# A change to a kernel

A Trainium2 kernel in Tile for eight cores. Each change is traced through the code before it is run; then its result is given, and at the end why.

## The inputs

From the reference program:

~~~python
kernel_name = 'mk_prb_d2_jaxref_r8_4bf721'
~~~

The reference program's inputs, by name, type and shape, before any split over the cores:

~~~text
L0_attn_x: bfloat16 [2, 1024, 512]
L0_attn_Wqkv: bfloat16 [512, 384]
L0_attn_bqkv: bfloat16 [384]
L0_attn_Wo: bfloat16 [128, 512]
L0_attn_bo: bfloat16 [512]
L0_ffn_W_res: bfloat16 [16, 512]
L0_ffn_W_pre: bfloat16 [4, 512]
L0_ffn_W_post: bfloat16 [4, 512]
L0_ffn_H_res_base: bfloat16 [4, 4]
L0_ffn_H_pre_base: bfloat16 [4]
L0_ffn_H_post_base: bfloat16 [4]
L0_ffn_gate: bfloat16 [1]
L0_ffn_W_branch: bfloat16 [128, 128]
L1_attn_Wq: bfloat16 [4096, 512]
L1_attn_Wk_down: bfloat16 [256, 512]
L1_attn_Wv_down: bfloat16 [256, 512]
L1_attn_Wk_up: bfloat16 [1024, 256]
L1_attn_Wv_up: bfloat16 [1024, 256]
L1_attn_Wo: bfloat16 [512, 4096]
L1_ffn_weight: bfloat16 [512, 512]
L1_ffn_lora_A: bfloat16 [8, 512, 16]
L1_ffn_lora_B: bfloat16 [8, 16, 512]
L1_ffn_gw1: bfloat16 [32, 512]
L1_ffn_gb1: bfloat16 [32]
L1_ffn_ln_gamma: bfloat16 [32]
L1_ffn_ln_beta: bfloat16 [32]
L1_ffn_gw2: bfloat16 [8, 32]
L1_ffn_gb2: bfloat16 [8]
~~~

## The kernel

This version passes the check below. Parts that the changes do not touch are left out, as marked.

~~~python
import ml_dtypes
import numpy as np
import concourse.bass as bass
from concourse import mybir
AL = mybir.AluOpType
AF = mybir.ActivationFunctionType
X = mybir.AxisListType.X
F32 = mybir.dt.float32
F16 = mybir.dt.float16
BF = mybir.dt.bfloat16
G8 = [list(range(8))]
ALL = ("core_a", "core_b", "hbm")
OUT_GROUPS = [(0, (7, 6, 5, 4)), (0, (3, 2, 1, 0)), (1, (7, 6, 5, 4)), (1, (3, 2)), (1, (1, 0))]
def input_shard_spec():
    return {
        "L0_attn_x": (None, ALL, None),
        "L1_attn_Wq": (ALL, None),
        "L1_attn_Wk_up": (ALL, None),
        "L1_attn_Wv_up": (ALL, None),
        "L1_attn_Wo": (None, ALL),
    }
def kernel(tc, ins, outs):
    nc = tc.nc
    V, A, G, PE, SP = nc.vector, nc.scalar, nc.gpsimd, nc.tensor, nc.sync
    out = outs[0]
    pid = SP.partition_id()
    eye = np.eye(128, dtype=np.float32)
    c_eye = nc.inline_tensor(eye, name="c_eye")
    c_idh = nc.inline_tensor(eye.astype(np.float16), name="c_idh")
    c_idb = nc.inline_tensor(eye.astype(ml_dtypes.bfloat16), name="c_idb")
    c_mask = nc.inline_tensor(np.triu(np.full((128, 128), -1e30, np.float32), 1).astype(ml_dtypes.bfloat16), name="c_mask")
    c_sel = nc.inline_tensor(np.repeat(np.eye(8, dtype=np.float32)[:, None, :], 128, axis=1), name="c_sel")
    with tc.tile_pool(name="w", bufs=1) as wp, tc.tile_pool(name="wk", bufs=2) as wk, \
            tc.tile_pool(name="ps", bufs=1, space=bass.MemoryType.PSUM) as ps:
        def psS(shape, dt, name):
            return ps.tile(shape, dt, name=name, tag="S", bufs=2)
        def psT(shape, dt, name):
            return ps.tile(shape, dt, name=name, tag="T", bufs=2)
        def psO(shape, dt, name):
            return ps.tile(shape, dt, name=name, tag="O", bufs=1)
        def psR(shape, dt, name):
            return ps.tile(shape, dt, name=name, tag="R", bufs=1)
        xt = wp.tile([128, 2, 512], BF, name="xt")
        idb = wp.tile([128, 128], BF, name="idb")
        idh = wp.tile([128, 128], F16, name="idh")
        w24 = wp.tile([24, 512], BF, name="w24")
        b24 = wp.tile([128, 24], BF, name="b24")
        SP.dma_start(out=xt[:, 0, :], in_=ins["L0_attn_x"][0, :, :])
        A.dma_start(out=idb[:], in_=c_idb[:, :])
        SP.dma_start(out=xt[:, 1, :], in_=ins["L0_attn_x"][1, :, :])
        G.dma_start(out=w24[0:16, :], in_=ins["L0_ffn_W_res"][:, :])
# ... lines 52 to 55 left out
        SP.dma_start(out=b24[:, 20:24], in_=ins["L0_ffn_H_post_base"][:].partition_broadcast(128))
        SP.dma_start(out=idh[:], in_=c_idh[:, :])
        wqkv = wp.tile([128, 4, 384], BF, name="wqkv")
        SP.dma_start(out=wqkv[:], in_=ins["L0_attn_Wqkv"][:, :].rearrange("(c p) n -> p c n", p=128))
        bqkv = wp.tile([128, 3], BF, name="bqkv")
        SP.dma_start(out=bqkv[:], in_=ins["L0_attn_bqkv"][:].rearrange("(t p) -> p t", p=128))
        gate = wp.tile([128, 1], BF, name="gate")
        SP.dma_start(out=gate[:], in_=ins["L0_ffn_gate"][:].partition_broadcast(128))
        wbr = wp.tile([128, 128], BF, name="wbr")
        SP.dma_start(out=wbr[:], in_=ins["L0_ffn_W_branch"][:, :])
        wo0 = wp.tile([128, 512], BF, name="wo0")
        SP.dma_start(out=wo0[:], in_=ins["L0_attn_Wo"][:, :])
        bo0 = wp.tile([1, 512], BF, name="bo0")
        SP.dma_start(out=bo0[:], in_=ins["L0_attn_bo"][:].unsqueeze(0))
        ident = wp.tile([128, 128], F32, name="ident")
        SP.dma_start(out=ident[:], in_=c_eye[:, :])
        nat = wp.tile([128, 16, 512], BF, name="nat", tag="big1")
# ... lines 73 to 76 left out
        wkun = wp.tile([128, 256], BF, name="wkun")
        SP.dma_start(out=wkun[:], in_=ins["L1_attn_Wk_up"][:, :])
        wvun = wp.tile([128, 256], BF, name="wvun")
# ... lines 80 to 82 left out
        loA = wp.tile([128, 4, 8, 16], BF, name="loA")
        for cb in range(4):
            SP.dma_start(out=loA[:, cb, :, :], in_=ins["L1_ffn_lora_A"][:, cb * 128:(cb + 1) * 128, :].rearrange("e p r -> p e r"))
        loB = wp.tile([128, 512], BF, name="loB")
        SP.dma_start(out=loB[:], in_=ins["L1_ffn_lora_B"][:, :, :].rearrange("e r o -> (e r) o"))
        gw1n = wp.tile([32, 512], BF, name="gw1n")
        SP.dma_start(out=gw1n[:], in_=ins["L1_ffn_gw1"][:, :])
        gw2n = wp.tile([8, 32], BF, name="gw2n")
        SP.dma_start(out=gw2n[:], in_=ins["L1_ffn_gw2"][:, :])
        gv = wp.tile([128, 3, 32], BF, name="gv")
        for k, nm in enumerate(("gb1", "ln_gamma", "ln_beta")):
            SP.dma_start(out=gv[:, k, :], in_=ins["L1_ffn_" + nm][:].partition_broadcast(128))
        gb2 = wp.tile([128, 8], BF, name="gb2")
        SP.dma_start(out=gb2[:], in_=ins["L1_ffn_gb2"][:].partition_broadcast(128))
        maskb = wp.tile([128, 128], BF, name="maskb")
        SP.dma_start(out=maskb[:], in_=c_mask[:, :])
        sel = wp.tile([128, 8], F32, name="sel")
        SP.dma_start(out=sel[:], in_=c_sel[bass.ds(pid, 1), :, :].rearrange("o p e -> (o p) e"))
        mhalf = wp.tile([128, 4], F32, name="mhalf")
        G.memset(mhalf[:], -0.5)
        mone = wp.tile([128, 1], F32, name="mone")
        G.memset(mone[:], -1.0)
        oneb = wp.tile([128, 128], BF, name="oneb")
        G.memset(oneb[:], 1.0)
        warm = wp.tile([128, 1], F32, name="warm")
        A.activation(out=warm[:], in_=mone[:], func=AF.Exp)
        Rk = [wp.tile([128, 2, 4, 5], F32, name="Rk%d" % k) for k in range(2)]
        Uk = [wp.tile([128, 2, 4, 5], F32, name="Uk%d" % k) for k in range(2)]
        Sk = [wp.tile([128, 2, 4, 5], F32, name="Sk%d" % k) for k in range(2)]
# ... lines 112 to 114 left out
        w24T = wp.tile([128, 4, 24], BF, name="w24T")
        ptw = psT([128, 4, 24], BF, "ptw")
        for cb in range(4):
            PE.transpose(out=ptw[:, cb, :], in_=w24[:, cb * 128:(cb + 1) * 128], identity=idb[:24, :24])
        A.copy(out=w24T[:], in_=ptw[:])
        xbT = wp.tile([128, 4, 2, 128], BF, name="xbT")
        for b in range(2):
            pt = psS([128, 4, 128], BF, "pt")
            for cb in range(4):
                PE.transpose(out=pt[:, cb, :], in_=xt[:, b, cb * 128:(cb + 1) * 128], identity=idb[:])
            A.copy(out=xbT[:, :, b, :], in_=pt[:])
        lps = psR([128, 3, 24], F32, "lps")
        for cb in range(4):
            PE.matmul(lps[:, 2, :], lhsT=oneb[:], rhs=w24T[:, cb, :], start=(cb == 0), stop=(cb == 3))
        w1s = wp.tile([128, 24], F32, name="w1s")
        A.copy(out=w1s[:], in_=lps[:, 2, :])
# ... lines 131 to 133 left out
        st0 = wp.tile([128, 2, 6], F32, name="st0")
        mv0 = wp.tile([128, 2, 2], F32, name="mv0")
# ... lines 136 to 138 left out
        ve0 = wp.tile([128, 2, 2], F32, name="ve0")
        rq0 = wp.tile([128, 2, 2], F32, name="rq0")
        nm0 = wp.tile([128, 2], F32, name="nm0")
        EPSR = 1.1920929e-07
        V.tensor_scalar(out=ve0[:, 0, :], in0=mv0[:, :, 1], scalar1=1.0 + EPSR, scalar2=EPSR * 1e-5, op0=AL.mult, op1=AL.add)
        V.tensor_scalar(out=ve0[:, 1, :], in0=mv0[:, :, 1], scalar1=1e-5, scalar2=None, op0=AL.add)
        V.tensor_scalar(out=nm0[:], in0=mv0[:, :, 0], scalar1=-1.0, scalar2=None, op0=AL.mult)
        for k in range(2):
            G.tensor_tensor(out=rq0[:, k, :], in0=ve0[:, k, :], in1=mhalf[:, 0:2], op=AL.pow)
        lc = wp.tile([128, 2, 24], F32, name="lc")
        lg = wp.tile([128, 2, 24], F32, name="lg")
# ... lines 150 to 153 left out
        rm = wp.tile([128, 2, 4], F32, name="rm")
        V.tensor_reduce(out=rm[:], in_=lg[:, :, 0:16].rearrange("p b (i j) -> p b i j", i=4), axis=X, op=AL.max)
        Zc = wp.tile([128, 2, 4, 4], F32, name="Zc")
        V.tensor_tensor(out=Zc[:], in0=lg[:, :, 0:16].rearrange("p b (i j) -> p b i j", i=4),
                        in1=rm[:].unsqueeze(3).to_broadcast([128, 2, 4, 4]), op=AL.subtract)
        cm = wp.tile([128, 2, 4], F32, name="cm")
        V.tensor_reduce(out=cm[:], in_=Zc[:].rearrange("p b i j -> p b j i"), axis=X, op=AL.max)
        Zd = wp.tile([128, 2, 4, 4], F32, name="Zd")
        V.tensor_tensor(out=Zd[:], in0=Zc[:], in1=cm[:].unsqueeze(2).to_broadcast([128, 2, 4, 4]), op=AL.subtract)
        Zr = [wp.tile([128, 2, 4, 4], F32, name="Zr%d" % k) for k in range(2)]
        V.tensor_scalar(out=Zr[0][:], in0=Zd[:], scalar1=-6.0, scalar2=None, op0=AL.max)
        ZT = Zr[0][:].rearrange("p b i j -> p b j i")
        V.tensor_tensor(out=Zd[:, :, :, 0:3], in0=Zr[0][:, :, :, 0:3], in1=Zr[0][:, :, :, 1:4], op=AL.subtract)
        V.tensor_tensor(out=Zr[1][:, :, :, 0:3], in0=ZT[:, :, :, 0:3], in1=ZT[:, :, :, 1:4], op=AL.subtract)
        for b in range(2):
            A.activation(out=Uk[0][:, b, :, 0:4], in_=cm[:, b, :].unsqueeze(1).to_broadcast([128, 4, 4]), func=AF.Exp, scale=10.0)
        A.activation(out=Rk[0][:, :, :, 4], in_=Zr[0][:, :, :, 3], func=AF.Exp, scale=10.0)
        A.activation(out=Rk[0][:, :, :, 1:4], in_=Zd[:, :, :, 0:3], func=AF.Exp, scale=10.0)
        A.activation(out=Rk[1][:, :, :, 4], in_=ZT[:, :, :, 3], func=AF.Exp, scale=10.0)
        sk_ready = A.activation(out=Rk[1][:, :, :, 1:4], in_=Zr[1][:, :, :, 0:3], func=AF.Exp, scale=10.0)
        KT = wp.tile([128, 2, 4, 4], F32, name="KT")
        A.activation(out=KT[:], in_=ZT, func=AF.Exp, scale=10.0)
        gsig = wp.tile([128, 1], F32, name="gsig")
        g1 = wp.tile([128, 1], F32, name="g1")
        Pk = wp.tile([128, 2, 4, 4], F32, name="Pk")
        Pg = wp.tile([128, 2, 4, 4], F32, name="Pg")
        def half(k):
            for b in range(2):
                V.tensor_tensor_scan(out=Sk[k][:, b, :, :].rearrange("p r m -> p (r m)"), data0=Rk[k][:, b, :, :].rearrange("p r m -> p (r m)"),
                                     data1=Uk[k][:, b, :, :].rearrange("p r m -> p (r m)"), initial=0.0, op0=AL.mult, op1=AL.add)
            for b in range(2):
                V.reciprocal(out=Uk[1 - k][:, b, :, 0:4], in_=Sk[k][:, b, :, 4].unsqueeze(1).to_broadcast([128, 4, 4]))
# ... lines 186 to 189 left out
        xh = wp.tile([128, 2, 512], F16, name="xh")
        nmr0 = wp.tile([128, 2], F32, name="nmr0")
        G.tensor_tensor(out=nmr0[:], in0=nm0[:], in1=rq0[:, 1, :], op=AL.mult)
        xhT = wp.tile([128, 4, 2, 128], F16, name="xhT")
# ... lines 194 to 200 left out
        ge = wp.tile([128, 1], F32, name="ge")
        gneg = wp.tile([128, 1], F32, name="gneg")
        gab = wp.tile([128, 2], F32, name="gab")
        G.tensor_scalar(out=gab[:, 0:1], in0=gate[:], scalar1=0.0, scalar2=None, op0=AL.min)
        G.tensor_scalar(out=ge[:], in0=gate[:], scalar1=-1.0, scalar2=None, op0=AL.mult)
        G.tensor_scalar(out=gneg[:], in0=ge[:], scalar1=0.0, scalar2=None, op0=AL.min)
        G.tensor_tensor(out=gab[:, 1:2], in0=gab[:, 0:1], in1=gneg[:], op=AL.add)
        gex = wp.tile([128, 3], F32, name="gex")
        A.activation(out=gex[:, 0:2], in_=gab[:], func=AF.Exp)
        G.tensor_scalar(out=gex[:, 1:2], in0=gex[:, 1:2], scalar1=1.0, scalar2=None, op0=AL.add)
        A.activation(out=gex[:, 2:3], in_=gneg[:], func=AF.Exp)
        G.tensor_tensor(out=gex[:, 1:2], in0=gex[:, 1:2], in1=mone[:], op=AL.pow)
        G.tensor_tensor(out=gsig[:], in0=gex[:, 0:1], in1=gex[:, 1:2], op=AL.mult)
        G.tensor_tensor(out=g1[:], in0=gex[:, 2:3], in1=gex[:, 1:2], op=AL.mult)
        hl = lg[:, :, 16:24].rearrange("p b (k n) -> p b k n", k=2)
        hx = wp.tile([128, 2, 2], F32, name="hx")
        V.tensor_reduce(out=hx[:], in_=hl, axis=X, op=AL.max)
        hd = wp.tile([128, 2, 2, 4], F32, name="hd")
        G.tensor_tensor(out=hd[:], in0=hl, in1=hx[:].unsqueeze(3).to_broadcast([128, 2, 2, 4]), op=AL.subtract)
        he = wp.tile([128, 2, 2, 4], F32, name="he")
        A.activation(out=he[:], in_=hd[:], func=AF.Exp)
        hs = wp.tile([128, 2, 2, 2], F32, name="hs")
        G.tensor_tensor(out=hs[:], in0=he[:, :, :, 0:2], in1=he[:, :, :, 2:4], op=AL.add)
        G.tensor_tensor(out=hs[:, :, :, 0], in0=hs[:, :, :, 0], in1=hs[:, :, :, 1], op=AL.add)
        G.tensor_tensor(out=hs[:, :, :, 1], in0=hs[:, :, :, 0], in1=mone[:].unsqueeze(2).to_broadcast([128, 2, 2]), op=AL.pow)
        hp = wp.tile([128, 2, 2, 4], F32, name="hp")
        G.tensor_tensor(out=hp[:], in0=he[:], in1=hs[:, :, :, 1].unsqueeze(3).to_broadcast([128, 2, 2, 4]), op=AL.mult)
        bq = wp.tile([128, 3], F32, name="bq")
        G.tensor_copy(out=bq[:], in_=bqkv[:])
        kv = wp.tile([128, 2, 2, 128], F16, name="kv")
        q0 = wp.tile([128, 2, 128], F16, name="q0")
        for which, dst in ((0, q0[:]), (1, kv[:, 0, :, :])):
            pq = psT([128, 2, 128], F32, "pq")
            for cb in range(4):
                PE.matmul(pq[:], lhsT=wqkv[:, cb, which * 128:(which + 1) * 128], rhs=xhT[:, cb, :, :],
                          start=(cb == 0), stop=(cb == 3))
            A.activation(out=dst, in_=pq[:], func=AF.Identity, bias=bq[:, which:which + 1])
        for b in range(2):
            pq = psT([128, 128], F32, "pq")
            for cb in range(4):
                PE.matmul(pq[:], lhsT=xhT[:, cb, b, :], rhs=wqkv[:, cb, 256:384], start=(cb == 0), stop=(cb == 3))
            A.copy(out=kv[:, 1, b, :], in_=pq[:])
        kvg = wp.tile([128, 8, 2, 2, 128], F16, name="kvg")
        with tc.collective(replica_groups=G8, shared_outs=[kvg[:]], sems=1) as cx:
            inc = cx.remote_dma_broadcast_einops(kvg[:].rearrange("p r a b t -> p r (a b t)"),
                                                 kv[:].rearrange("p a b t -> p (a b t)"),
                                                 remote_sem=cx.sems[0], repeat="R p f -> S p R f")
            cx.wait_inc(cx.sems[0], inc, acquire=[kvg[:]])
        isq = float(1.0 / np.sqrt(128.0))
        x1p = psS([128, 2, 512], F32, "x1p")
        dgp = wp.tile([128, 2, 2, 4, 128], F16, name="dgp")
        dgg = wp.tile([128, 128], F16, name="dgg")
        G.tensor_tensor(out=dgg[:], in0=idh[:], in1=g1[:].to_broadcast([128, 128]), op=AL.mult)
        for b in range(2):
            for k in range(2):
                G.tensor_tensor(out=dgp[:, b, k, :, :], in0=idh[:].unsqueeze(1).to_broadcast([128, 4, 128]),
                                in1=hp[:, b, k, :].unsqueeze(2).to_broadcast([128, 4, 128]), op=AL.mult)
        for b in range(2):
            PE.matmul(x1p[:, b, :], lhsT=idb[:], rhs=xt[:, b, :], start=True, stop=False)
            PE.matmul(x1p[:, b, :], lhsT=oneb[0:1, :], rhs=bo0[:], start=False, stop=False)
            PE.matmul(x1p[:, b, :], lhsT=dgg[:], rhs=xh[:, b, :], start=False, stop=False)
        for b in range(2):
            s0 = psS([128, 1024], F32, "S")
            for hh in range(2):
                PE.matmul(s0[:, hh * 512:(hh + 1) * 512], lhsT=q0[:, b, :], rhs=kvg[:, hh * 4:hh * 4 + 4, 0, b, :],
                          start=True, stop=True)
            nm = wk.tile([128, 1], F32, name="nm0")
            V.tensor_reduce(out=nm[:], in_=s0[:], axis=X, op=AL.max, negate=True)
            nms = wk.tile([128, 1], F32, name="nms0")
            G.tensor_scalar(out=nms[:], in0=nm[:], scalar1=isq, scalar2=None, op0=AL.mult)
            p0 = wk.tile([128, 1024], F16, name="p0")
            l0 = wk.tile([128, 1], F32, name="l0")
            A.activation(out=p0[:], in_=s0[:], func=AF.Exp, scale=isq, bias=nms[:], accum_out=l0[:])
            li = wk.tile([128, 1], F32, name="li0")
            G.tensor_tensor(out=li[:], in0=l0[:], in1=mone[:], op=AL.pow)
            dg = wk.tile([128, 128], F16, name="dg0")
            G.tensor_tensor(out=dg[:], in0=idh[:], in1=li[:].to_broadcast([128, 128]), op=AL.mult)
            o0 = psO([128, 128], F32, "o0")
            for kt in range(8):
# ... lines 280 to 282 left out
                if kt % 4 == 3:
                    ppT = wk.tile([128, 4, 128], F16, name="ppT")
# ... lines 285 to 288 left out
            oT = wk.tile([128, 128], F16, name="oT0")
# ... lines 290 to 294 left out
            xpT = wk.tile([128, 128], F16, name="xpT")
# ... lines 296 to 298 left out
            yb = wk.tile([128, 128], F16, name="yb")
# ... lines 300 to 302 left out
        wqT = wp.tile([128, 4, 4, 128], BF, name="wqT")
        woT = wp.tile([128, 4, 512], BF, name="woT")
        wdT = wp.tile([128, 4, 8, 2, 32], BF, name="wdT")
        wkuT = wp.tile([128, 2, 128], BF, name="wkuT")
        wvuT = wp.tile([128, 2, 128], BF, name="wvuT")
        wfT = wp.tile([128, 4, 512], BF, name="wfT")
        gw1T = wp.tile([128, 4, 32], F32, name="gw1T")
        gw2T = wp.tile([32, 8], F32, name="gw2T")
        def tr4(name):
            return psT([128, 4, 128], BF, "ptw")
        for kv_, src in ((0, wkdn), (1, wvdn)):
# ... lines 314 to 324 left out
        for jj in range(2):
            PE.transpose(out=p4[:, jj, :], in_=wkun[:, jj * 128:(jj + 1) * 128], identity=idb[:])
            PE.transpose(out=p4[:, 2 + jj, :], in_=wvun[:, jj * 128:(jj + 1) * 128], identity=idb[:])
        A.copy(out=wkuT[:], in_=p4[:, 0:2, :])
        A.copy(out=wvuT[:], in_=p4[:, 2:4, :])
        for ob in range(4):
            p4 = tr4("f")
            for cb in range(4):
                PE.transpose(out=p4[:, cb, :], in_=wfn[:, ob, cb * 128:(cb + 1) * 128], identity=idb[:])
            A.copy(out=wfT[:, :, ob * 128:(ob + 1) * 128], in_=p4[:])
        for ob in range(4):
            p4 = tr4("o")
            for h in range(4):
                PE.transpose(out=p4[:, h, :], in_=won[:, ob, h * 128:(h + 1) * 128], identity=idb[:])
            A.copy(out=woT[:, :, ob * 128:(ob + 1) * 128], in_=p4[:])
        p4 = psT([128, 4, 32], BF, "ptw")
        for cb in range(4):
            PE.transpose(out=p4[:, cb, :], in_=gw1n[:, cb * 128:(cb + 1) * 128], identity=idb[:32, :32])
        A.copy(out=gw1T[:], in_=p4[:])
        p4 = psT([32, 8], BF, "ptw")
        PE.transpose(out=p4[:], in_=gw2n[:], identity=idb[:8, :8])
        A.copy(out=gw2T[:], in_=p4[:])
        for b in range(2):
            V.scalar_tensor_tensor(out=Pk[:, b, :, :], in0=KT[:, b, :, :], scalar=gsig[:], in1=Uk[1][:, b, :, 0:4], op0=AL.mult, op1=AL.mult)
        for b in range(2):
            V.tensor_tensor(out=Pg[:, b, :, :], in0=Pk[:, b, :, :], in1=Uk[0][:, b, 0, 0:4].unsqueeze(2).to_broadcast([128, 4, 4]), op=AL.mult)
        x1 = wp.tile([128, 2, 512], F32, name="x1")
        dgr = wp.tile([128, 2, 4, 4, 128], F16, name="dgr", tag="big2")
        st = wp.tile([128, 2, 6], F32, name="ln1_st")
        mv = wp.tile([128, 2, 2], F32, name="ln1_mv")
        rs = wp.tile([128, 2], F32, name="ln1_rs")
        ve = wp.tile([128, 2], F32, name="ln1_ve")
        xn16 = wp.tile([128, 2, 512], F16, name="xn16")
        xn32 = wp.tile([128, 2, 512], F32, name="xn32")
        xnT16 = [wp.tile([128, 4, 128], F16, name="xnT16%d" % b) for b in range(2)]
        xnT32 = wp.tile([128, 2, 4, 128], F32, name="xnT32")
        xg = [wp.tile([128, 8, 4, 128], F16, name="xg%d" % b) for b in range(2)]
        latS = [wp.tile([128, 16, 4, 8], F16, name="latS%d" % b) for b in range(2)]
        LT = [wp.tile([128, 128, 4, 8], F16, name="LT%d" % b) for b in range(2)]
        cnt = wp.tile([128, 16], F32, name="cnt")
        cntg = wp.tile([128, 8, 16], F32, name="cntg")
        with tc.collective(replica_groups=G8, shared_outs=[xg[0][:], xg[1][:], LT[0][:], LT[1][:], cntg[:]], sems=5) as cx:
            def gather(k, dst, src, tile_):
                inc = cx.remote_dma_broadcast_einops(dst, src, remote_sem=cx.sems[k], repeat="R p f -> S p R f")
                cx.wait_inc(cx.sems[k], inc, acquire=[tile_])
            for b in range(2):
                for i in range(4):
                    for j in range(4):
                        k = i * 4 + j
                        if k % 4 == 2:
                            A.activation(out=dgr[:, b, i, j, :], in_=idh[:], func=AF.Copy, scale=Pg[:, b, j, i:i + 1])
                        elif k % 4 == 1:
                            G.tensor_tensor(out=dgr[:, b, i, j, :], in0=idh[:], in1=Pg[:, b, j, i:i + 1].to_broadcast([128, 128]), op=AL.mult)
                        else:
                            V.tensor_scalar(out=dgr[:, b, i, j, :], in0=idh[:], scalar1=Pg[:, b, j, i:i + 1], scalar2=None, op0=AL.mult)
                for i in range(4):
                    for j in range(4):
                        PE.matmul(x1p[:, b, i * 128:(i + 1) * 128], lhsT=dgr[:, b, i, j, :], rhs=xh[:, b, j * 128:(j + 1) * 128],
                                  start=False, stop=(i == 3 and j == 3))
                V.bn_stats(out=st[:, b, :], in_=x1p[:, b, :])
                V.bn_aggr(out=mv[:, b, :], in_=st[:, b, :])
                V.tensor_scalar(out=ve[:, b:b + 1], in0=mv[:, b, 1:2], scalar1=1e-5, scalar2=None, op0=AL.add)
                G.tensor_tensor(out=rs[:, b:b + 1], in0=ve[:, b:b + 1], in1=mhalf[:, 0:1], op=AL.pow)
            for b in range(2):
                V.tensor_scalar(out=xn16[:, b, :], in0=x1p[:, b, :], scalar1=mv[:, b, 0:1], scalar2=rs[:, b:b + 1],
                                op0=AL.subtract, op1=AL.mult)
                pt = psT([128, 4, 128], F16, "pt")
                for cb in range(4):
                    PE.transpose(out=pt[:, cb, :], in_=xn16[:, b, cb * 128:(cb + 1) * 128], identity=idh[:])
                A.copy(out=xnT16[b][:], in_=pt[:])
                gather(b, xg[b][:].rearrange("p r c t -> p r (c t)"), xnT16[b][:].rearrange("p c t -> p (c t)"), xg[b][:])
            for b in range(2):
# ... lines 397 to 416 left out
            oh = wp.tile([128, 2, 2, 8], F32, name="oh")
            tg = wp.tile([128, 2, 2], F32, name="tg")
# ... lines 419 to 422 left out
            hh = wp.tile([128, 2, 32], F32, name="hh")
            V.tensor_tensor(out=hh[:], in0=ph[:], in1=gv[:, 0, :].unsqueeze(1).to_broadcast([128, 2, 32]), op=AL.add)
            hst = wp.tile([128, 2, 6], F32, name="hst")
            hmv = wp.tile([128, 2, 2], F32, name="hmv")
            hrs = wp.tile([128, 2], F32, name="hrs")
# ... lines 428 to 441 left out
            hT = wp.tile([32, 2, 128], F32, name="hT")
# ... lines 443 to 446 left out
            gt = wp.tile([128, 2, 8], F32, name="gt")
            V.tensor_tensor(out=gt[:], in0=pg[:], in1=gb2[:].unsqueeze(1).to_broadcast([128, 2, 8]), op=AL.add)
            m8 = wp.tile([128, 2, 8], F32, name="m8")
            for b in range(2):
                V.max(out=m8[:, b, :], in_=gt[:, b, :])
            for b in range(2):
                V.tensor_tensor(out=oh[:, b, :, :], in0=gt[:, b, :].unsqueeze(1).to_broadcast([128, 2, 8]),
                                in1=m8[:, b, 0:2].unsqueeze(2).to_broadcast([128, 2, 8]), op=AL.is_equal)
            dm = wp.tile([128, 2], F32, name="dm")
            V.tensor_tensor(out=dm[:], in0=m8[:, :, 1], in1=m8[:, :, 0], op=AL.subtract)
            ed = wp.tile([128, 2], F32, name="ed")
            A.activation(out=ed[:], in_=dm[:], func=AF.Exp)
            V.tensor_scalar(out=dm[:], in0=ed[:], scalar1=1.0, scalar2=None, op0=AL.add)
            V.reciprocal(out=tg[:, :, 0], in_=dm[:])
            V.tensor_tensor(out=tg[:, :, 1], in0=tg[:, :, 0], in1=ed[:], op=AL.mult)
            ones = wp.tile([128, 128], F32, name="ones")
            G.memset(ones[:], 1.0)
            pc = psR([128, 16], F32, "ph")
            for b in range(2):
                PE.matmul(pc[:], lhsT=ones[:], rhs=oh[:, b, :, :].rearrange("p k e -> p (k e)"), start=(b == 0), stop=(b == 1))
            V.tensor_copy(out=cnt[:], in_=pc[:])
            gather(4, cntg[:], cnt[:], cntg[:])
        call = wp.tile([128, 16], F32, name="call")
        V.tensor_reduce(out=call[:], in_=cntg[:].rearrange("p r e -> p e r"), axis=X, op=AL.add)
        V.tensor_scalar(out=call[:], in0=call[:], scalar1=768.0, scalar2=0.0625, op0=AL.is_le, op1=AL.mult)
        resid = wp.tile([128, 2, 512], F32, name="resid")
        def ffn(b):
            wk0 = wk.tile([128, 2, 8], F32, name="wk0")
            for k in range(2):
                V.scalar_tensor_tensor(out=wk0[:, k, :], in0=oh[:, b, k, :], scalar=tg[:, b, k:k + 1],
                                       in1=call[:, k * 8:(k + 1) * 8], op0=AL.mult, op1=AL.mult)
            we = wk.tile([128, 8], F32, name="we")
            V.tensor_tensor(out=we[:], in0=wk0[:, 0, :], in1=wk0[:, 1, :], op=AL.add)
            pa = psR([128, 8, 16], F32, "pa")
            for cb in range(4):
                PE.matmul(pa[:], lhsT=xnT16[b][:, cb, :], rhs=loA[:, cb, :, :], start=(cb == 0), stop=(cb == 3))
            tm = wk.tile([128, 8, 16], F16, name="tm")
            V.tensor_tensor(out=tm[:], in0=pa[:], in1=we[:].unsqueeze(2).to_broadcast([128, 8, 16]), op=AL.mult)
            ptm = psT([128, 128], F16, "pt")
            PE.transpose(out=ptm[:], in_=tm[:].rearrange("p e r -> p (e r)"), identity=idh[:])
            tmT = wk.tile([128, 128], F16, name="tmT")
            A.copy(out=tmT[:], in_=ptm[:])
            pf = psR([128, 512], F32, "pa")
            for cb in range(4):
                PE.matmul(pf[:], lhsT=xnT16[b][:, cb, :], rhs=wfT[:, cb, :], start=(cb == 0), stop=False)
            PE.matmul(pf[:], lhsT=tmT[:], rhs=loB[:], start=False, stop=True)
            V.tensor_tensor(out=resid[:, b, :], in0=pf[:], in1=x1[:, b, :], op=AL.add)
        QT = wp.tile([128, 4, 2, 1024], F16, name="QT", tag="big1")
        KVt = wp.tile([128, 2, 2, 1024], F16, name="KVt", tag="big2")
        KTt = KVt[:, 0, :, :]
        Vt = KVt[:, 1, :, :].rearrange("p b (h d) -> p b h d", h=8)
        def project_q(b, hf, h):
            pq = psT([128, 512], F32, "pp")
            for cb in range(4):
                PE.matmul(pq[:], lhsT=wqT[:, cb, h, :], rhs=xg[b][:, hf * 4:hf * 4 + 4, cb, :], start=(cb == 0), stop=(cb == 3))
            A.activation(out=QT[:, h, b, hf * 512:(hf + 1) * 512], in_=pq[:], func=AF.Copy, scale=isq)
        def project_k(b, hf):
            pk = psT([128, 512], F32, "pp")
            for jj in range(2):
                PE.matmul(pk[:], lhsT=wkuT[:, jj, :], rhs=LT[b][:, :, jj, hf * 4:hf * 4 + 4].rearrange("p a h -> p h a"),
                          start=(jj == 0), stop=(jj == 1))
            V.tensor_copy(out=KTt[:, b, hf * 512:(hf + 1) * 512], in_=pk[:])
        def project_v(b, hf):
            pv = psT([128, 4, 128], F32, "pp")
            for h4 in range(4):
                for jj in range(2):
                    PE.matmul(pv[:, h4, :], lhsT=LT[b][:, :, 2 + jj, hf * 4 + h4], rhs=wvuT[:, jj, :], start=(jj == 0), stop=(jj == 1))
            V.tensor_copy(out=Vt[:, b, hf * 4:hf * 4 + 4, :], in_=pv[:])
        def units(b):
            return [lambda hf=hf, h=h: project_q(b, hf, h) for hf in (1, 0) for h in range(4)] + \
                   [lambda hf=hf: project_k(b, hf) for hf in range(2)] + [lambda hf=hf: project_v(b, hf) for hf in range(2)]
        TILES = [(g, gi, b, t) for g, (b, tiles) in enumerate(OUT_GROUPS) for gi, t in enumerate(tiles)]
        state = {"ev": 0}
        parts = [wp.tile([128, len(tiles), 512], BF, name="part%d" % g) for g, (b, tiles) in enumerate(OUT_GROUPS)]
        Ps, dgs = {}, {}
        def scores(k):
            g, gi, b, t = TILES[k]
            n = (t + 1) * 128
            P = Ps[k] = wk.tile([128, 4, n], F16, name="P", tag="P")
            nmx = wk.tile([128, 4], F32, name="nmx")
            ls = wk.tile([128, 4], F32, name="ls")
            inv = wk.tile([128, 4], F32, name="inv")
            dg = dgs[k] = wk.tile([128, 4, 128], F16, name="dg")
            hstep = 1 if n > 512 else 2
            for h0 in range(0, 4, hstep):
                s = psS([128, 1024], F32, "S")
                for hx_ in range(hstep):
                    h = h0 + hx_
                    o = hx_ * 512
                    lq = QT[:, h, b, t * 128:(t + 1) * 128]
                    for c0 in range(0, n, 512):
                        c1 = min(n, c0 + 512)
                        last = c1 == n
                        PE.matmul(s[:, o + c0:o + c1], lhsT=lq, rhs=KTt[:, b, c0:c1], start=True, stop=not last)
                        if last:
                            PE.matmul(s[:, o + n - 128:o + n], lhsT=idb[:], rhs=maskb[:], start=False, stop=True)
                if hstep == 1:
                    V.tensor_reduce(out=nmx[:, h0:h0 + 1], in_=s[:, 0:n], axis=X, op=AL.max, negate=True)
                else:
                    V.tensor_reduce(out=nmx[:, h0:h0 + 2], in_=s[:].rearrange("p (a k) -> p a k", a=2)[:, :, 0:n],
                                    axis=X, op=AL.max, negate=True)
                for hx_ in range(hstep):
                    h = h0 + hx_
                    A.activation(out=P[:, h, :], in_=s[:, hx_ * 512:hx_ * 512 + n], func=AF.Exp, bias=nmx[:, h:h + 1],
                                 accum_out=ls[:, h:h + 1])
                V.reciprocal(out=inv[:, h0:h0 + hstep], in_=ls[:, h0:h0 + hstep])
                G.tensor_tensor(out=dg[:, h0:h0 + hstep, :], in0=idh[:].unsqueeze(1).to_broadcast([128, hstep, 128]),
                                in1=inv[:, h0:h0 + hstep].unsqueeze(2).to_broadcast([128, hstep, 128]), op=AL.mult)
        def values(k):
            g, gi, b, t = TILES[k]
            P, dg = Ps.pop(k), dgs.pop(k)
            po = psO([128, 512], F32, "po")
            for kt in range(t + 1):
                pp = psT([128, 512], F32, "pp")
                for h in range(4):
                    PE.matmul(pp[:, h * 128:(h + 1) * 128], lhsT=P[:, h, kt * 128:(kt + 1) * 128], rhs=dg[:, h, :], start=True, stop=True)
                PT = wk.tile([128, 512], F16, name="PT", bufs=4)
                state["ev"] += 1
                if state["ev"] % 2 == 0:
                    A.copy(out=PT[:], in_=pp[:])
                else:
                    V.tensor_copy(out=PT[:], in_=pp[:])
                PE.matmul(po[:], lhsT=Vt[:, b, kt, :], rhs=PT[:], start=(kt == 0), stop=(kt == t))
            OT = wk.tile([128, 4, 128], F16, name="OT")
            A.copy(out=OT[:].rearrange("p h q -> p (h q)"), in_=po[:])
            pr = psR([128, 512], F32, "pa")
            for h in range(4):
                PE.matmul(pr[:], lhsT=OT[:, h, :], rhs=woT[:, h, :], start=(h == 0), stop=(h == 3))
            V.scalar_tensor_tensor(out=parts[g][:, gi, :], in0=resid[:, b, :], scalar=sel[:, t:t + 1], in1=pr[:],
                                   op0=AL.mult, op1=AL.add)
        def emit(g):
            b, tiles = OUT_GROUPS[g]
            ng = len(tiles)
            part = parts[g]
            ro = wk.tile([16, ng * 512], BF, name="ro", tag="ro", bufs=1)
            fin = wk.tile([128, ng, 512], BF, name="fin", tag="fin", bufs=1)
            with tc.collective(replica_groups=G8, shared_ins=[part[:]], shared_outs=[ro[:], fin[:]], sems=2) as cx:
                inc = cx.remote_dma_broadcast_einops(ro[:], part[:].rearrange("p g n -> p (g n)"), remote_sem=cx.sems[0],
                                                     reduce="R (S h) n -> S h n", op=AL.add)
                cx.wait_inc(cx.sems[0], inc, acquire=[ro[:]])
                inc = cx.remote_dma_broadcast_einops(fin[:].rearrange("p g n -> p (g n)"), ro[:], remote_sem=cx.sems[1],
                                                     repeat="R h n -> S (R h) n")
                cx.wait_inc(cx.sems[1], inc, acquire=[fin[:]])
            for gi, t in enumerate(tiles):
                SP.dma_start(out=out[b, t * 128:(t + 1) * 128, :], in_=fin[:, gi, :])
        for u in units(0):
            u()
        fill = units(1)
        scores(0)
        ffn(0)
        for k in range(16):
            if k < 15:
                if k == 7:
                    while fill:
                        fill.pop(0)()
                scores(k + 1)
            for _ in range(2):
                if fill:
                    fill.pop(0)()
            if k == 4:
                ffn(1)
            values(k)
            if k == 15 or TILES[k + 1][0] != TILES[k][0]:
                emit(TILES[k][0])
~~~

## The check

Each version is built for the chip and then run in the instruction-level simulator with its race detector on. The run must end, and the outputs must be finite and agree with the reference within bounds. A version can fail by a data race, a semaphore race, a deadlock, NaN or inf, wrong values, a read of memory that it has not written, or a refusal by the build. The simulator fills memory that was never written with NaN and refuses most reads of bytes that still belong to an earlier tile. Tile gives a tile its slot at its first write; tiles of one tag take their slots in the order in which the code first writes them, while other ready work may be reordered; a deadlock over slots is found when the kernel is built.

## Change 1, to the kernel above

~~~diff
--- before.py
+++ after.py
@@ -28,7 +28,9 @@
     c_eye = nc.inline_tensor(eye, name="c_eye")
     c_idh = nc.inline_tensor(eye.astype(np.float16), name="c_idh")
     c_idb = nc.inline_tensor(eye.astype(ml_dtypes.bfloat16), name="c_idb")
-    c_mask = nc.inline_tensor(np.triu(np.full((128, 128), -1e30, np.float32), 1).astype(ml_dtypes.bfloat16), name="c_mask")
+    mask = np.zeros((128, 1024), np.float32)
+    mask[:, 896:] = np.triu(np.full((128, 128), -1e30, np.float32), 1)
+    c_mask = nc.inline_tensor(mask.astype(ml_dtypes.bfloat16), name="c_mask")
     c_sel = nc.inline_tensor(np.repeat(np.eye(8, dtype=np.float32)[:, None, :], 128, axis=1), name="c_sel")
     with tc.tile_pool(name="w", bufs=1) as wp, tc.tile_pool(name="wk", bufs=2) as wk, \
             tc.tile_pool(name="ps", bufs=1, space=bass.MemoryType.PSUM) as ps:
@@ -94,7 +96,7 @@
             SP.dma_start(out=gv[:, k, :], in_=ins["L1_ffn_" + nm][:].partition_broadcast(128))
         gb2 = wp.tile([128, 8], BF, name="gb2")
         SP.dma_start(out=gb2[:], in_=ins["L1_ffn_gb2"][:].partition_broadcast(128))
-        maskb = wp.tile([128, 128], BF, name="maskb")
+        maskb = wp.tile([128, 1024], BF, name="maskb")
         SP.dma_start(out=maskb[:], in_=c_mask[:, :])
         sel = wp.tile([128, 8], F32, name="sel")
         SP.dma_start(out=sel[:], in_=c_sel[bass.ds(pid, 1), :, :].rearrange("o p e -> (o p) e"))
@@ -240,7 +242,7 @@
             for cb in range(4):
                 PE.matmul(pq[:], lhsT=xhT[:, cb, b, :], rhs=wqkv[:, cb, 256:384], start=(cb == 0), stop=(cb == 3))
             A.copy(out=kv[:, 1, b, :], in_=pq[:])
-        kvg = wp.tile([128, 8, 2, 2, 128], F16, name="kvg")
+        kvg = wp.tile([128, 8, 2, 2, 128], F16, name="kvg", tag="big3")
         with tc.collective(replica_groups=G8, shared_outs=[kvg[:]], sems=1) as cx:
             inc = cx.remote_dma_broadcast_einops(kvg[:].rearrange("p r a b t -> p r (a b t)"),
                                                  kv[:].rearrange("p a b t -> p (a b t)"),
@@ -355,12 +357,12 @@
         rs = wp.tile([128, 2], F32, name="ln1_rs")
         ve = wp.tile([128, 2], F32, name="ln1_ve")
         xn16 = wp.tile([128, 2, 512], F16, name="xn16")
-        xn32 = wp.tile([128, 2, 512], F32, name="xn32")
+        xn32 = wp.tile([128, 2, 512], F32, name="xn32", tag="sh0")
         xnT16 = [wp.tile([128, 4, 128], F16, name="xnT16%d" % b) for b in range(2)]
-        xnT32 = wp.tile([128, 2, 4, 128], F32, name="xnT32")
+        xnT32 = wp.tile([128, 2, 4, 128], F32, name="xnT32", tag="sh1")
         xg = [wp.tile([128, 8, 4, 128], F16, name="xg%d" % b) for b in range(2)]
         latS = [wp.tile([128, 16, 4, 8], F16, name="latS%d" % b) for b in range(2)]
-        LT = [wp.tile([128, 128, 4, 8], F16, name="LT%d" % b) for b in range(2)]
+        LT = [wp.tile([128, 128, 4, 8], F16, name="LT%d" % b, tag="big%d" % (3 + b)) for b in range(2)]
         cnt = wp.tile([128, 16], F32, name="cnt")
         cntg = wp.tile([128, 8, 16], F32, name="cntg")
         with tc.collective(replica_groups=G8, shared_outs=[xg[0][:], xg[1][:], LT[0][:], LT[1][:], cntg[:]], sems=5) as cx:
@@ -482,7 +484,7 @@
                 PE.matmul(pa[:], lhsT=xnT16[b][:, cb, :], rhs=loA[:, cb, :, :], start=(cb == 0), stop=(cb == 3))
             tm = wk.tile([128, 8, 16], F16, name="tm")
             V.tensor_tensor(out=tm[:], in0=pa[:], in1=we[:].unsqueeze(2).to_broadcast([128, 8, 16]), op=AL.mult)
-            ptm = psT([128, 128], F16, "pt")
+            ptm = psR([128, 128], F16, "pa")
             PE.transpose(out=ptm[:], in_=tm[:].rearrange("p e r -> p (e r)"), identity=idh[:])
             tmT = wk.tile([128, 128], F16, name="tmT")
             A.copy(out=tmT[:], in_=ptm[:])
@@ -516,95 +518,140 @@
             return [lambda hf=hf, h=h: project_q(b, hf, h) for hf in (1, 0) for h in range(4)] + \
                    [lambda hf=hf: project_k(b, hf) for hf in range(2)] + [lambda hf=hf: project_v(b, hf) for hf in range(2)]
         TILES = [(g, gi, b, t) for g, (b, tiles) in enumerate(OUT_GROUPS) for gi, t in enumerate(tiles)]
+        NT = len(TILES)
         state = {"ev": 0}
-        parts = [wp.tile([128, len(tiles), 512], BF, name="part%d" % g) for g, (b, tiles) in enumerate(OUT_GROUPS)]
-        Ps, dgs = {}, {}
-        def scores(k):
+        parts = {}
+        Ps, invs = {}, {}
+        def score_units(k):
             g, gi, b, t = TILES[k]
             n = (t + 1) * 128
             P = Ps[k] = wk.tile([128, 4, n], F16, name="P", tag="P")
             nmx = wk.tile([128, 4], F32, name="nmx")
             ls = wk.tile([128, 4], F32, name="ls")
-            inv = wk.tile([128, 4], F32, name="inv")
-            dg = dgs[k] = wk.tile([128, 4, 128], F16, name="dg")
+            inv = invs[k] = wk.tile([128, 4], F16, name="inv")
             hstep = 1 if n > 512 else 2
-            for h0 in range(0, 4, hstep):
+            def unit(h0):
                 s = psS([128, 1024], F32, "S")
                 for hx_ in range(hstep):
                     h = h0 + hx_
                     o = hx_ * 512
-                    lq = QT[:, h, b, t * 128:(t + 1) * 128]
                     for c0 in range(0, n, 512):
                         c1 = min(n, c0 + 512)
-                        last = c1 == n
-                        PE.matmul(s[:, o + c0:o + c1], lhsT=lq, rhs=KTt[:, b, c0:c1], start=True, stop=not last)
-                        if last:
-                            PE.matmul(s[:, o + n - 128:o + n], lhsT=idb[:], rhs=maskb[:], start=False, stop=True)
-                if hstep == 1:
-                    V.tensor_reduce(out=nmx[:, h0:h0 + 1], in_=s[:, 0:n], axis=X, op=AL.max, negate=True)
-                else:
-                    V.tensor_reduce(out=nmx[:, h0:h0 + 2], in_=s[:].rearrange("p (a k) -> p a k", a=2)[:, :, 0:n],
-                                    axis=X, op=AL.max, negate=True)
+                        PE.matmul(s[:, o + c0:o + c1], lhsT=QT[:, h, b, t * 128:(t + 1) * 128], rhs=KTt[:, b, c0:c1], start=True, stop=True)
                 for hx_ in range(hstep):
                     h = h0 + hx_
-                    A.activation(out=P[:, h, :], in_=s[:, hx_ * 512:hx_ * 512 + n], func=AF.Exp, bias=nmx[:, h:h + 1],
-                                 accum_out=ls[:, h:h + 1])
-                V.reciprocal(out=inv[:, h0:h0 + hstep], in_=ls[:, h0:h0 + hstep])
-                G.tensor_tensor(out=dg[:, h0:h0 + hstep, :], in0=idh[:].unsqueeze(1).to_broadcast([128, hstep, 128]),
-                                in1=inv[:, h0:h0 + hstep].unsqueeze(2).to_broadcast([128, hstep, 128]), op=AL.mult)
-        def values(k):
+                    o = hx_ * 512
+                    sm = wk.tile([128, 1024], F32, name="sm", bufs=3)
+                    V.tensor_tensor_reduce(out=sm[:, 0:n], in0=s[:, o:o + n], in1=maskb[:, 1024 - n:1024], scale=-1.0, scalar=3.0e38,
+                                           op0=AL.add, op1=AL.min, accum_out=nmx[:, h:h + 1])
+                    A.activation(out=P[:, h, :], in_=sm[:, 0:n], func=AF.Exp, bias=nmx[:, h:h + 1], scale=-1.0, accum_out=ls[:, h:h + 1])
+                if h0 + hstep == 4:
+                    with nc.allow_low_precision("softmax weights"):
+                        V.reciprocal(out=inv[:], in_=ls[:])
+            return [lambda h0=h0: unit(h0) for h0 in range(0, 4, hstep)]
+        def value_units(k):
             g, gi, b, t = TILES[k]
-            P, dg = Ps.pop(k), dgs.pop(k)
-            po = psO([128, 512], F32, "po")
-            for kt in range(t + 1):
-                pp = psT([128, 512], F32, "pp")
+            P, inv = Ps.pop(k), invs.pop(k)
+            po = {}
+            PTs = {}
+            chunks = [list(range(c, min(c + 2, t + 1))) for c in range(0, t + 1, 2)]
+            def trans(c):
+                kts = chunks[c]
+                pp = psT([128, 2, 512], F16, "pp")
+                for j, kt in enumerate(kts):
+                    for h in range(4):
+                        PE.transpose(out=pp[:, j, h * 128:(h + 1) * 128], in_=P[:, h, kt * 128:(kt + 1) * 128], identity=idh[:])
+                PT = PTs[c] = wk.tile([128, 2, 512], F16, name="PT", bufs=3)
+                state["ev"] += 1
+                m = len(kts)
+                if state["ev"] % 3 == 0:
+                    A.copy(out=PT[:, 0:m, :], in_=pp[:, 0:m, :])
+                else:
+                    V.tensor_copy(out=PT[:, 0:m, :], in_=pp[:, 0:m, :])
+            def av(c):
+                if c == 0:
+                    po[0] = psO([128, 512], F32, "po")
+                for j, kt in enumerate(chunks[c]):
+                    PE.matmul(po[0][:], lhsT=Vt[:, b, kt, :], rhs=PTs[c][:, j, :], start=(kt == 0), stop=(kt == t))
+            invB = {}
+            def inverse():
+                pb = psR([128, 512], F32, "pa")
                 for h in range(4):
-                    PE.matmul(pp[:, h * 128:(h + 1) * 128], lhsT=P[:, h, kt * 128:(kt + 1) * 128], rhs=dg[:, h, :], start=True, stop=True)
-                PT = wk.tile([128, 512], F16, name="PT", bufs=4)
-                state["ev"] += 1
-                if state["ev"] % 2 == 0:
-                    A.copy(out=PT[:], in_=pp[:])
-                else:
-                    V.tensor_copy(out=PT[:], in_=pp[:])
-                PE.matmul(po[:], lhsT=Vt[:, b, kt, :], rhs=PT[:], start=(kt == 0), stop=(kt == t))
-            OT = wk.tile([128, 4, 128], F16, name="OT")
-            A.copy(out=OT[:].rearrange("p h q -> p (h q)"), in_=po[:])
-            pr = psR([128, 512], F32, "pa")
-            for h in range(4):
-                PE.matmul(pr[:], lhsT=OT[:, h, :], rhs=woT[:, h, :], start=(h == 0), stop=(h == 3))
-            V.scalar_tensor_tensor(out=parts[g][:, gi, :], in0=resid[:, b, :], scalar=sel[:, t:t + 1], in1=pr[:],
-                                   op0=AL.mult, op1=AL.add)
+                    PE.matmul(pb[:, h * 128:(h + 1) * 128], lhsT=inv[:, h:h + 1].to_broadcast([128, 128]), rhs=idh[:], start=True, stop=True)
+                invB[0] = wk.tile([128, 512], F32, name="invB")
+                A.copy(out=invB[0][:], in_=pb[:])
+            OT = {}
+            def norm():
+                OT[0] = wk.tile([128, 4, 128], F16, name="OT")
+                V.tensor_tensor(out=OT[0][:].rearrange("p h q -> p (h q)"), in0=po[0][:], in1=invB[0][:], op=AL.mult)
+            def oproj():
+                if gi == 0:
+                    parts[g] = wp.tile([128, len(OUT_GROUPS[g][1]), 512], BF, name="part%d" % g, tag=("sh0", "sh1", "part2", "part3", "part4")[g])
+                pr = psR([128, 512], F32, "pa")
+                for h in range(4):
+                    PE.matmul(pr[:], lhsT=OT[0][:, h, :], rhs=woT[:, h, :], start=(h == 0), stop=(h == 3))
+                V.scalar_tensor_tensor(out=parts[g][:, gi, :], in0=resid[:, b, :], scalar=sel[:, t:t + 1], in1=pr[:],
+                                       op0=AL.mult, op1=AL.add)
+                if gi == len(OUT_GROUPS[g][1]) - 1:
+                    emit(g)
+            nchunk = len(chunks)
+            us = []
+            for c in range(nchunk + 1):
+                if c < nchunk:
+                    us.append(lambda c=c: trans(c))
+                if c == min(1, nchunk - 1):
+                    us.append(inverse)
+                if c >= 1:
+                    us.append(lambda c=c: av(c - 1))
+            us.append(norm)
+            return us, oproj
         def emit(g):
             b, tiles = OUT_GROUPS[g]
             ng = len(tiles)
             part = parts[g]
-            ro = wk.tile([16, ng * 512], BF, name="ro", tag="ro", bufs=1)
-            fin = wk.tile([128, ng, 512], BF, name="fin", tag="fin", bufs=1)
+            ro = wk.tile([16, 4 * 512], BF, name="ro")
+            fin = wk.tile([128, 4, 512], BF, name="fin")
             with tc.collective(replica_groups=G8, shared_ins=[part[:]], shared_outs=[ro[:], fin[:]], sems=2) as cx:
-                inc = cx.remote_dma_broadcast_einops(ro[:], part[:].rearrange("p g n -> p (g n)"), remote_sem=cx.sems[0],
+                inc = cx.remote_dma_broadcast_einops(ro[:, 0:ng * 512], part[:, 0:ng, :].rearrange("p g n -> p (g n)"), remote_sem=cx.sems[0],
                                                      reduce="R (S h) n -> S h n", op=AL.add)
                 cx.wait_inc(cx.sems[0], inc, acquire=[ro[:]])
-                inc = cx.remote_dma_broadcast_einops(fin[:].rearrange("p g n -> p (g n)"), ro[:], remote_sem=cx.sems[1],
+                inc = cx.remote_dma_broadcast_einops(fin[:, 0:ng, :].rearrange("p g n -> p (g n)"), ro[:, 0:ng * 512], remote_sem=cx.sems[1],
                                                      repeat="R h n -> S (R h) n")
                 cx.wait_inc(cx.sems[1], inc, acquire=[fin[:]])
             for gi, t in enumerate(tiles):
                 SP.dma_start(out=out[b, t * 128:(t + 1) * 128, :], in_=fin[:, gi, :])
+        def merge(a, b):
+            res = []
+            na, nb = len(a), len(b)
+            j = 0
+            for i, u in enumerate(a):
+                res.append(u)
+                while j < nb and (j + 1) * na <= (i + 1) * nb:
+                    res.append(b[j])
+                    j += 1
+            return res + b[j:]
         for u in units(0):
             u()
         fill = units(1)
-        scores(0)
-        ffn(0)
-        for k in range(16):
-            if k < 15:
+        for u in score_units(0):
+            u()
+        late = None
+        for k in range(NT):
+            us, oproj = value_units(k)
+            seq = us[:2] + ([late] if late is not None else []) + us[2:]
+            if k < NT - 1:
                 if k == 7:
-                    while fill:
-                        fill.pop(0)()
-                scores(k + 1)
-            for _ in range(2):
-                if fill:
-                    fill.pop(0)()
+                    for u in fill:
+                        u()
+                    fill = []
+                su = score_units(k + 1)
+                fl = [fill.pop(0) for _ in range(min(2, len(fill)))]
+                seq = merge(seq, merge(su, fl))
+            for u in seq:
+                u()
+            if k == 0:
+                ffn(0)
             if k == 4:
                 ffn(1)
-            values(k)
-            if k == 15 or TILES[k + 1][0] != TILES[k][0]:
-                emit(TILES[k][0])
+            late = oproj
+        late()
~~~

### Trace

**Step 1. The diff in order.**
- c_mask becomes [128,1024], and maskb follows: 256 to 2048 B per partition.
- kvg takes tag big3. LT[0] takes big3, LT[1] big4.
- xn32 takes sh0 and xnT32 takes sh1; part0 and part1 join them.
- ptm in `ffn` moves from PSUM tag T to R.
- `scores` becomes `score_units`: the mask matmul goes, and `tensor_tensor_reduce` writes sm (3 slots) and nmx. inv becomes F16; dg goes.
- `values` becomes `value_units`: transposes, a broadcast inverse, a late division, a deferred `oproj`.
- `emit`: ro and fin have fixed width and two slots each.
- The main loop merges units; `ffn(0)` moves behind the k=0 units.

**Step 2. Mask.** `mask[:, 896:] = np.triu(..., 1)` puts the diagonal block last. The read is `maskb[:, 1024 - n:1024]`. For t=0, n=128, this is columns 896..1023. For t=3, n=512, 384 zeros and then the block; for t=7, all 1024. The block always meets keys n-128..n-1, as the removed matmul did. The DMA fills all 1024 columns.

**Step 3. Does the new reduction give the same softmax?** With s+mask scaled by -1, sm = -(s+mask). A min that starts at 3.0e38 gives nmx = -max. ACT then computes exp(-1·sm + nmx) = exp(s+mask-max). A masked element has sm = 1e30, below 3e38, and its exp is 0. This takes `scale` as applied to the op0 result; the Trainium skill does not say. Operands: in0 is PSUM F32, in1 SBUF BF, one PSUM input only, as the skill's PSUM page demands of VectorE. Both outputs are F32 in SBUF. The signs fit no other reading with the ACT's `scale=-1.0`.

**Step 4. Score matmuls.** For n=640 the chunks are 0:512 and 512:640, each start and stop, each inside one bank of the two-bank S slot. For n≤512, hstep=2 and o is 0 or 512, one bank per head. All of s[:, o:o+n] is written before it is read.

**Step 5. F16 inverse.** ls lies between 1 and 1024, so 1/ls ≥ 0.00098, a normal fp16 number; the old dg was F16 too. The low-precision output sits inside `nc.allow_low_precision`. The reciprocal runs when h0+hstep == 4: h0=3 or h0=2, after all four ls columns are written.

**Step 6. Where is the division applied?** pb[p, h*128+q] = Σ_k inv[k,h]·idh[k,q] = inv[q,h] on every p. po has partitions d and columns (h q). `norm` multiplies them elementwise: right indices. The stationary operand has free step 0 with F16 on both sides, and partitions still come from dim 0. The four matmuls each start in one bank on disjoint columns; the skill's PSUM page says start clears bits, not data, and nothing accumulates afterwards, so earlier columns survive.

**Step 7. Transposes.** pp is [128,2,512] F16 = 2048 B, one bank, so T stays at 2 banks; S 4, O 1, R 1 make 8. Output dtype F16 equals input. Each write is 128 consecutive two-byte elements at an even offset, so every pair is an aligned word. With t=2, chunks are [0,1],[2]; m=1 for the second, the copy takes 0:1, and `av` reads only j=0.

**Step 8. Unit order.** t=7: trans0, trans1, inverse, av0, trans2, av1, trans3, av2, av3, norm. t=3: trans0, trans1, inverse, av0, av1, norm. t=0: trans0, inverse, av0, norm. `us[:2]` with t=0 puts late after the inverse; the earlier OT exists by then.

**Step 9. Can slots deadlock?** PT has 3: trans(c) needs av(c-3), written earlier. O: av0(k) comes after norm(k-1). R: pb is copied out before pr, and in `ffn` pa→tm, ptm→tmT, pf run strictly in turn. OT(k) needs oproj(k-2), which runs in the sequence of k-1. P(k+1) and inv(k+1) need tile k-1's readers, which are all in sequence k-1. invB likewise. S is freed within each unit. Every release precedes the next claim in the code.

**Step 10. Is resid ready for the deferred oproj?** `ffn(0)` stands after sequence 0; oproj(0) runs in sequence 1. `ffn(1)` stands after k=4; the first b=1 tile, k=8, has its oproj in sequence 9. fill has 12 units, two per trip, gone after k=5, and k=7 flushes anyway before `score_units(8)`. emit follows gi == last: k=3,7,11,13,15, the last through the closing `late()`.

**Step 11. Does a peer write LT[0] over a kvg still being read?** Both are 8192 B. kvg's printed readers are the s0 matmuls (and perhaps the left-out lines 280 to 282), all ahead of the second collective. LT[0] is in that collective's `shared_outs`, so its claim follows kvg's release, and peers must learn of readiness from it. ro and fin already reused one slot under peer writes in the same way. No kvg reader depends on the second collective, so no cycle forms.

**Step 12. sh0 and sh1.** xn32 and xnT32 are 4096 B each; part0 and part1 are 4·512·2 = 4096 B. Printed lines show no use of the former past the router section (397 to 446 partly left out). part0's first write is the k=0 oproj, later in the code; part1's at k=4.

**Step 13. ro and fin.** For ng=2 only columns 0:1024 of ro and fin[:,0:2] are written, and only those are read. Two slots rotate among five groups; the out DMAs release them.

**Step 14. Space.** Changes: maskb +1792, sm +12288, invB +4096, PT +2048, ro +4096, fin +4096, dg -2048, kvg -8192, xn pair -8192: net +9984 B. nat's 16 blocks match wq 4, won 4, wfn 4, wkdn 2, wvdn 2, so those look like views. A sum of the printed tiles on that basis comes to roughly 197,000 B before, 207,000 after, against 224-16 KiB, about 208 KiB, by the skill's SBUF page. The margin is about 6 KB; tiles in left-out lines could narrow it, so the total cannot be closed exactly.

**Step 15. Weighing.** No fault was followed to a failure. The riskiest new access is the peers' write into LT[0] over kvg, closed by `shared_outs=[xg[0][:], xg[1][:], LT[0][:], ...]` standing after all kvg reads. What remains open is SBUF space and the builder's reading of `tensor_tensor_reduce`. The forecast is a pass, with a build refusal as the second likeliest result.

Verdict before the run: it passes the check (chance of passing: 77 in 100).

### Result

The version passed the check.

## Why change 1 passed

A near version failed with a data race:

~~~text
concourse.bass_interp.WorkerRaceCondition: Worker process crashed during simulation: 7 (exit code 1)
Worker 7 raised bass_rust.RaceCondition: Multi-core race on part_2261: prior op issued by core 6, current op issued by core 6 (detected on core 6)
WRITE(part_2261) without proper synchronization with prior op READ(part_1578) that updates collective_6_88 to 8, but this WRITE only waited on collective_6_88 >= 0.
[cut]
~~~

From that version to this one:

~~~diff
--- before.py
+++ after.py
@@ -358,7 +358,7 @@
         ve = wp.tile([128, 2], F32, name="ln1_ve")
         xn16 = wp.tile([128, 2, 512], F16, name="xn16")
-        xn32 = wp.tile([128, 2, 512], F32, name="xn32")
+        xn32 = wp.tile([128, 2, 512], F32, name="xn32", tag="sh0")
         xnT16 = [wp.tile([128, 4, 128], F16, name="xnT16%d" % b) for b in range(2)]
-        xnT32 = wp.tile([128, 2, 4, 128], F32, name="xnT32")
+        xnT32 = wp.tile([128, 2, 4, 128], F32, name="xnT32", tag="sh1")
         xg = [wp.tile([128, 8, 4, 128], F16, name="xg%d" % b) for b in range(2)]
         latS = [wp.tile([128, 16, 4, 8], F16, name="latS%d" % b) for b in range(2)]
@@ -587,5 +587,5 @@
             def oproj():
                 if gi == 0:
-                    parts[g] = wk.tile([128, 4, 512], BF, name="part")
+                    parts[g] = wp.tile([128, len(OUT_GROUPS[g][1]), 512], BF, name="part%d" % g, tag=("sh0", "sh1", "part2", "part3", "part4")[g])
                 pr = psR([128, 512], F32, "pa")
                 for h in range(4):
~~~

It was easiest to break at the rewrite of a `part` buffer after `emit`. The `reduce=` broadcast is a pull: all eight cores read each core's `part`, and `cx.sems[0]` counts those reads, 64 before the source may be rewritten (settled rule of the tools). But the wait is `cx.wait_inc(cx.sems[0], inc, acquire=[ro[:]])`: it executes nothing and makes later users of `ro` wait. `part` stands in `shared_ins`, not in `acquire`, so a later write to its bytes waits for no such count.

The near version drew `parts[g]` from `wk` under one tag, with the pool's two slots for five groups. A third group's first write would then land on the first group's source. The message shows that kind of pair: WRITE(part_2261) against READ(part_1578), which updates `collective_6_88` to 8, while the write waited on >= 0. Which groups these are is likely 2 and 0; the message names none.

This version gives each group its own slot, `tag=("sh0", "sh1", "part2", "part3", "part4")[g]`. No part is written once its pull has begun. The two borrowed slots hold `xn32` and `xnT32` earlier, which the printed lines only allocate, beside the `ln1_` tiles, and never show as sources of a pull. The kernel before the change was protected likewise, by five separate `part%d` tiles.

On a chip. No chip run of this version is shown, and a pass in the simulator leaves that open.

The trace in hindsight. The pass was forecast, but the real risk was never closed: step 12 checked sizes and earlier owners of `sh0` and `sh1`, not whether a pulled `part` is ever rewritten, and step 15 ranked `LT[0]` over `kvg` as riskiest.

Step 11 is false in "ro and fin already reused one slot under peer writes": `ro` is filled by this core's own pull (`reduce=`); only `fin` is pushed to by peers.

Step 13 is false in "the out DMAs release them": those DMAs read `fin[:, gi, :]`; `ro` is read by the second broadcast.

Steps 11, 12 and 14 leaned partly on left-out lines. The result settles that the build finds space and that `tensor_tensor_reduce` gives values within bounds. The net 9984 B recounts correctly.

To carry over. When a buffer that peers pull with `reduce=` moves to another pool or tag, check whether its slot is written again after the pull, and whether that buffer itself stands in the `acquire` of the wait; an `acquire` of the destination alone does not order the rewrite.
